# A change to a kernel

A Trainium2 kernel in raw Bass. Each change is traced through the code before it is run; then its result is given, and at the end why.

## The inputs

From the reference program:

~~~python
kernel_name = 'mk_adj_resnorm_d2_adj_r2_01cb90'
~~~

The reference program's inputs, by name, type and shape:

~~~text
x: float32 [128, 128, 128]
adj: float32 [128, 128]
L0_gnn_W1: float32 [256, 128]
L0_gnn_b1: float32 [256]
L0_gnn_g1: float32 [256]
L0_gnn_be1: float32 [256]
L0_gnn_W2: float32 [128, 256]
L0_gnn_b2: float32 [128]
L0_gnn_g2: float32 [128]
L0_gnn_be2: float32 [128]
L1_gnn_Wg0: float32 [128, 128]
L1_gnn_bg0: float32 [128]
L1_gnn_Wg1: float32 [128, 128]
L1_gnn_bg1: float32 [128]
L1_gnn_Wih: float32 [4, 512, 128]
L1_gnn_Whh: float32 [4, 512, 128]
L1_gnn_bih: float32 [4, 512]
L1_gnn_bhh: float32 [4, 512]
~~~

## The kernel

This version passes the check below. Parts that the changes do not touch are left out, as marked.

~~~python
from contextlib import ExitStack
from dataclasses import dataclass
import numpy as np
import concourse.bass as bass
from concourse import mybir
ALU = mybir.AluOpType
ACT = mybir.ActivationFunctionType
AX_X = mybir.AxisListType.X
F32 = mybir.dt.float32
F16 = mybir.dt.float16
P = 128
BANK = 512
CB = BANK // P
GB = 2 * CB
EPS = 1e-5
W_SCALE = 16.0
AGG_SCALE = 16.0
I, F, G, O = range(4)
T_TILE = 16
@dataclass(frozen=True)
class Unit:
# ... lines 22 to 28 left out
    def last(self):
        return self.s == self.p - 1
    @property
    def kept(self):
        return self.p == 4 and self.last
# ... lines 34 to 57 left out
N_EARLY, N_GROUPED = 2 * 16, 28
# ... lines 59 to 70 left out
def late_units():
    order = [Unit(*(int(k) for k in word.split("."))) for word in LATE.split()]
    done = {Unit(1, n, 0) for n in range(N_EARLY)}
    for u in order:
# ... lines 75 to 77 left out
        done.add(u)
# ... lines 79 to 82 left out
UNITS = [Unit(1, n, 0) for n in range(N_EARLY)] + late_units()
NUMBER = {u: n for n, u in enumerate(UNITS)}
GATE0 = [sum(len(u.gates) for u in UNITS[:n]) for n in range(len(UNITS) + 1)]
PART0 = [sum(not u.first for u in UNITS[:n]) for n in range(len(UNITS) + 1)]
HALVES0 = [sum(not u.kept for u in UNITS[:n]) for n in range(len(UNITS) + 1)]
EARLY_RING, LATE_RING = 3, 6
def needs_before(n):
    u = UNITS[n]
    return UNITS[n - 1] in sources(u) or (not u.first and UNITS[n - 1] == Unit(u.p, u.tile, u.s - 1))
def halves_through(n):
    return HALVES0[n + 1]
def gate_bank(q):
    return q % EARLY_RING if q < GATE0[N_GROUPED] else (q - GATE0[N_GROUPED]) % LATE_RING
def gate_before(q):
    first = GATE0[N_GROUPED]
# ... lines 98 to 101 left out
N_SCALARE = 4
# ... lines 103 to 109 left out
def ln_slots():
    moves, lands, turns, stats, moments = {}, {}, {}, {}, {}
    end = len(UNITS) - 1
# ... lines 113 to 118 left out
    for tile in range(P // T_TILE):
        written = max(NUMBER[v] for v in sources(Unit(4, tile, 0)))
        if tile not in MOVED:
            wanted.append((max(written + 2, NUMBER[Unit(4, tile, 0)]), tile))
            continue
# ... lines 124 to 133 left out
            places.append((at, (tile, r)))
            free[tile in MOVED] = at + 1
    for at, piece in sorted(places):
        if piece[1] == 3 or piece[0] not in MOVED:
            put(turns, at, piece)
        put(stats, at + 1, piece)
        if piece[1] >= 2:
            put(moments, at + 1, (piece[0], 0 if piece[1] == 2 else 3))
    return moves, lands, turns, stats, moments
MOVES, LANDS, TURNS, STATS, MOMENTS = ln_slots()
def in_order(table):
    return [piece for n in sorted(table) for piece in table[n]]
MOVE_ORDER, TURN_ORDER, STAT_ORDER, MOMENT_ORDER = (in_order(t) for t in (MOVES, TURNS, STATS, MOMENTS))
assert MOVE_ORDER == in_order(LANDS)
TAIL = MOMENTS[len(UNITS) - 1]
# ... lines 149 to 154 stand in the diff
    parts = {}
    for n in sorted(MOMENTS):
        for piece in MOMENTS[n]:
            if piece in POOLED:
                for k, r in enumerate(moment_rows(piece)):
                    later = (0, 1, 3)[k] if piece[0] + 1 in MOVED else 0
                    parts.setdefault(n + later, []).append((piece, r))
    return parts
def write_slots():
    slots = {}
    move_of = {tile: n for n in MOVES for tile in MOVES[n]}
    for n in sorted(MOMENTS):
        for tile, r in MOMENTS[n]:
            at = n + (3 if r == 3 else 4)
            if r == 0 and move_of.get(tile + 2, at) <= n + 7:
# ... lines 170 to 175 left out
def resnorm_gnn_kernel(nc, x, adj, W1, b1, g1, be1, W2, b2, g2, be2,
# ... lines 177 to 183 left out
    PERIODS = Wih.shape[0]
    NG = 4 * PERIODS
    TILES = P // T_TILE
# ... lines 187 to 190 left out
    with ExitStack() as ctx:
        def sb(name, shape, dt=F32):
            return ctx.enter_context(nc.sbuf_tensor(name, shape, dt))
        def sem(name):
            return ctx.enter_context(nc.semaphore(name))
        ident = sb("ident", [P, P])
# ... lines 197 to 239 left out
        x1_tile = [half.rearrange("p k (t n) -> p (k t) n", n=P) for half in
                   [ring[:, 2 * k:2 * k + 2, :] for k in range(3)] + [slots[:, 10 + 2 * k:12 + 2 * k, :] for k in range(3)]]
        X1_RING = len(x1_tile)
# ... lines 243 to 248 left out
        for n, (p, k) in enumerate((p, k) for p, count in CELLS.items() for k in range(count)):
# ... lines 250 to 256 left out
        RELUS = 4
# ... lines 258 to 263 left out
        w12_rows = blocks[:, 28:32, :]
# ... lines 265 to 280 left out
        end_mv = sb("end_mv", [P, TILES, 5, 4 * CB])
        ps = ctx.enter_context(nc.psum_tensor("ps", [P, 8, BANK], F32))
        OUT = (2, 3, 4, 5)
        U0, Z, H0, U1, GNN = (3, 4), (5, 6), (7, 3), (4, 5), (6, 7)
        TURN = 6
        N_BLOCKED_GROUP = GROUPS - 2
        ld_adj, ld_w12, ld_wg, ld_vec, ld_bg = (
            sem(f"ld_{n}") for n in ("adj", "w12", "wg", "vec", "bg"))
        ld_lstm = [sem(f"ld_lstm{job}") for job in range(W_JOBS)]
        consts_done, prep_pe, prep_dve, dinv_done = (
            sem(n) for n in ("consts_done", "prep_pe", "prep_dve", "dinv_done"))
        w_turned, w_hi_done, w_lo_done = sem("w_turned"), sem("w_hi_done"), sem("w_lo_done")
        x_loaded = [sem(f"x_loaded{k}") for k in range(4)]
        agg_summed, agg_hi_done, agg_lo_done = sem("agg_summed"), sem("agg_hi_done"), sem("agg_lo_done")
        chan_summed, chan_stored, chan_stats = sem("chan_summed"), sem("chan_stored"), sem("chan_stats")
        bn_moments, bn_rstd_done, bn_step, bn_ready = (
            sem("bn_moments"), sem("bn_rstd_done"), sem("bn_step"), sem("bn_ready"))
        ahead_done, eps_added = sem("ahead_done"), sem("eps_added")
        g2_done, counts_set = sem("g2_done"), sem("counts_set")
        relu_done, out_summed, out_stored, out_stats = (
            sem("relu_done"), sem("out_summed"), sem("out_stored"), sem("out_stats"))
        res_loaded = [sem(f"res_loaded{k}") for k in range(4)]
        x1_spilled = [sem(f"x1_spilled{k}") for k in range(4)]
        z_ready, z_turned, y_ready, y_stats, ln_var, ln_step, ln_rstd, ln_offset, x1_ready = (
            sem(n) for n in ("z_ready", "z_turned", "y_ready", "y_stats", "ln_var", "ln_step", "ln_rstd",
                             "ln_offset", "x1_ready"))
        x1_ready_too = sem("x1_ready_too")
        u0_summed, u0_copied = sem("u0_summed"), sem("u0_copied")
        h0_summed, h0_copied = sem("h0_summed"), sem("h0_copied")
        u1_summed, u1_copied = sem("u1_summed"), sem("u1_copied")
        gnn_summed, gnn_hi_done, gnn_lo_done = sem("gnn_summed"), sem("gnn_hi_done"), sem("gnn_lo_done")
        gate_summed, gate_done, cell_part, cell_done, tanh_done, hid_done, hi_done, lo_done = (
            sem(n) for n in ("gate_summed", "gate_done", "cell_part", "cell_done", "tanh_done", "hid_done",
                             "hi_done", "lo_done"))
        x1_loaded = [sem(f"x1_loaded{k}") for k in range(X1_RING)]
# ... lines 316 to 321 stand in the diff
        out_written = [sem(f"out_written{k}") for k in range(X1_RING)]
        def split_weights(job):
            if job < PERIODS:
                return wih[:, :, job * BANK:(job + 1) * BANK]
            return whh[:, :, (job - PERIODS) * BANK:(job - PERIODS + 1) * BANK]
        def wait(eng, semaphore, count):
            if not isinstance(count, int) or count > 0:
                eng.wait_ge(semaphore, count)
        def columns(buffer, u):
            if u.blocked:
                return buffer[:, 0:BANK].rearrange("k (q t b) -> k t q b", q=4, b=CB)
            if u.p == 1:
                return buffer[:, 0:BANK].rearrange("k (t b) -> k t b", b=CB)
            return buffer[:, 0:u.cols].rearrange("k (w b) -> k w b", b=B)
        def gate_columns(buffer, u):
# ... lines 337 to 345 left out
            return hist[:, part, u.times(), :]
        def unit_output(u, part):
            if u.blocked:
                t0 = 32 * (u.tile - N_GROUPED)
                return hist[:, part, t0:t0 + 32, B - 4 * CB:B].rearrange("k t (q b) -> k t q b", b=CB)
            if u.p == 1:
                return hist[:, part, :, u.tile * CB:(u.tile + 1) * CB]
            if u.last:
                return hist[:, part, u.times(), :]
            return columns(hid_bufs[u.p, u.tile % CELLS[u.p]][:, part, :], u)
        def unit_cell(n):
            u = UNITS[n]
            if u.p == 1:
                return acts[:, n % 2, G, :]
            return cell_bufs[u.p, u.tile % CELLS[u.p]][:, 0:u.cols]
# ... lines 361 to 367 stand in the diff
        def _(sp):
            sp.dma_start(adj_n[:], adj).then_inc(ld_adj, 16)
            def load_x(c, slot):
                wait(sp, agg_summed, c - 3)
                sp.dma_start(x_in[:, slot, :].rearrange("p (b d) -> p b d", b=CB),
                             x_rows[:, c * CB:(c + 1) * CB, :]).then_inc(x_loaded[slot], 16)
            for c in range(4):
                load_x(c, c)
            sp.dma_start(bg1_rows, bg1.rearrange("(a n) -> a n", a=1).broadcast_to([P, P])).then_inc(ld_bg, 16)
            sp.dma_start(wg0_sb[:], Wg0).then_inc(ld_wg, 16)
            sp.dma_start(wg1_sb[:], Wg1).then_inc(ld_wg, 16)
            def load_weights(job):
                rows = Wih[job] if job < PERIODS else Whh[job - PERIODS + 1]
                sp.dma_start(lstm_rows[:, 4 * job:4 * job + 4, :], rows.rearrange("(g p) d -> p g d", p=P))\
                    .then_inc(ld_lstm[job], 16)
            for c in range(4, CHUNKS):
                load_x(c, c % 4)
                if c in W_LOAD_AT:
                    load_weights(W_LOAD_AT.index(c))
            def load_residual(g):
                sp.dma_start(res[g % 4], x_rows[:, g * GB:(g + 1) * GB, :]).then_inc(res_loaded[g % 4], 16)
            def spill(g):
                sp.wait_ge(x1_ready, scaled_through(g))
                if g == 0:
                    sp.wait_ge(x1_ready_too, len(VECTOR_ROWS))
                sp.dma_start(x1_rows[:, g * GB:(g + 1) * GB, :], res[g % 4]).then_inc(x1_spilled[g % 4], 16)
            sp.wait_ge(chan_summed, H1 * CHUNKS)
            for g in range(4):
                load_residual(g)
            for g in range(GROUPS):
                spill(g)
                if 2 <= g < GROUPS - 2:
                    sp.wait_ge(x1_spilled[(g - 2) % 4], 16 * ((g - 2) // 4 + 1))
                    sp.wait_ge(u0_summed, 2 * (g - 1))
                    load_residual(g + 2)
            def load_x1(tile):
                sp.dma_start(x1_tile[tile % X1_RING], x1_dram[:, tile * T_TILE:(tile + 1) * T_TILE, :])\
                    .then_inc(x1_loaded[tile % X1_RING], 16)
            for k in range(4):
                sp.wait_ge(x1_spilled[k], 16 * (GROUPS // 4))
            sp.wait_ge(gnn_summed, 2 * GROUPS)
            sp.wait_ge(gate_done, GATE0[N_EARLY])
            for tile in range(X1_RING):
                load_x1(tile)
            def move_rows(tile):
                n = MOVE_ORDER.index(tile)
                for s, done in enumerate((hi_done, lo_done)):
                    sp.wait_ge(done, halves_through(max(NUMBER[v] for v in sources(Unit(4, tile, 0)))))
                    wait(sp, h_added, 16 * (2 * n - 1 + s) if n else 0)
                    for m in range(CB):
                        t = tile * T_TILE + 4 * m
                        sp.dma_start(h_rows[:, s, 3 * m:3 * m + 3, :],
                                     hist[:, s, t:t + 3, :].rearrange("p t b -> p (t b)"),
                                     transpose=True).then_inc(h_moved[s], 16)
            def write_rows(piece):
                if piece in BY_SCALARE:
# ... lines 424 to 429 stand in the diff
                sp.dma_start(
                    out[:, tile * T_TILE:(tile + 1) * T_TILE, :].rearrange(
                        "b (m r) d -> b m r d", r=4)[:, :, rows, :],
                    x1_tile[tile % X1_RING].rearrange("p (m r) d -> p m r d", r=4)[:, :, rows, :])\
                    .then_inc(out_written[tile % X1_RING], 16)
                if piece[1] == 3 and tile + X1_RING < TILES:
                    sp.wait_ge(out_written[tile % X1_RING], 32 * (tile // X1_RING + 1))
                    sp.wait_ge(h_added, 32 * (len(MOVED) - 1))
                    load_x1(tile + X1_RING)
            for n in range(N_EARLY, max(WRITES) + 1):
                for tile in MOVES.get(n, ()):
                    move_rows(tile)
                for piece in WRITES.get(n, ()):
                    write_rows(piece)
            for k in range(X1_RING):
                sp.wait_ge(out_written[k], 32 * len(range(k, TILES, X1_RING)))
        @block.gpsimd
        def _(pool):
            nc.gpsimd.memset(vec_rows, 0.0).then_inc(consts_done, 1)
            nc.gpsimd.memset(ident[:], 0.0).then_inc(consts_done, 1)
# ... lines 450 to 455 left out
            for m, fill in ((off_diagonal, 0.0), (ident, 1.0), (ident16, 1.0)):
# ... lines 457 to 467 left out
            for n, (g, b0, b1) in enumerate(LN_PIECES):
# ... lines 469 to 474 left out
                if n < N_SCALARE:
                    nc.gpsimd.tensor_tensor(mv[:, 2, b0:b1], mv[:, 1, b0:b1], mv[:, 4, b0:b1], ALU.mult)\
                        .then_inc(ln_offset, 1)
                    continue
                if n == N_SCALARE:
                    pool.wait_ge(x1_ready, scaled_through(1))
                for b in range(GB):
                    row = res[g % 4][:, b, :]
                    last = nc.gpsimd.tensor_scalar(row, row, mv[:, 1, b:b + 1], mv[:, 4, b:b + 1],
                                                   ALU.subtract, ALU.mult)
                last.then_inc(x1_ready, 1)
            def add_rows(tile, s):
                n = MOVE_ORDER.index(tile)
                rows = first_rows(x1_tile[tile % X1_RING])
                pool.wait_ge(x1_loaded[tile % X1_RING], 16 * (tile // X1_RING + 1))
                pool.wait_ge(h_moved[s], 16 * CB * (n + 1))
                wait(pool, h_added, 16 * (2 * n + s))
                nc.gpsimd.dma_start(rows, h_rows[:, s, :, :].rearrange("p (m r) d -> p m (r d)", r=3),
                                    accum_op=ALU.add).then_inc(h_added, 16)
            def raise_rows(piece):
                n = MOMENT_ORDER.index(piece)
                tile, rows = piece[0], moment_rows(piece)
                cols = slice(rows.start * CB, rows.stop * CB)
                mv = end_mv[:, tile, :, :]
# ... lines 499 to 505 stand in the diff
                        .then_inc(end_offset, 1)
            def scale_row(piece, r):
                n, tile = MOMENT_ORDER.index(piece), piece[0]
                mv = end_mv[:, tile, :, :]
                pool.wait_ge(end_step, 4 * (n + 1))
                pool.wait_ge(end_rstd, n + 1)
                for m in range(CB):
                    row = x1_tile[tile % X1_RING][:, 4 * m + r, :]
                    k = r * CB + m
                    last = nc.gpsimd.tensor_scalar(row, row, mv[:, 1, k:k + 1], mv[:, 4, k:k + 1],
                                                   ALU.subtract, ALU.mult)
                if r == moment_rows(piece).stop - 1:
                    last.then_inc(end_scaled, 1)
            for n in range(N_EARLY, len(UNITS)):
# ... lines 520 to 524 left out
                    if piece not in MOMENTS.get(n, ()):
                        scale_row(piece, r)
                for piece in MOMENTS.get(n, ()):
                    raise_rows(piece)
                    for part, r in PARTS.get(n, ()):
                        if part == piece:
                            scale_row(piece, r)
        @block.tensor
        def _(pe):
            def keep_busy(bank, times):
                for _ in range(times):
                    nc.tensor.matmul(ps[:, bank, 0:P], ones[:], ones[:], start=True, stop=True)
            pe.wait_ge(consts_done, N_CONSTS - 3)
            keep_busy(3, 3)
            pe.wait_ge(ld_adj, 16)
# ... lines 540 to 552 stand in the diff
                for b in range(CB):
                    last = nc.tensor.matmul(ps[:, c % 2, b * P:(b + 1) * P], x_in[:, c % 4, b * P:(b + 1) * P],
                                            ahatT[:], start=True, stop=True)
                last.then_inc(agg_summed, 1)
            def low(c, h):
                pe.wait_ge(agg_lo_done, c + 1)
                nc.tensor.matmul(ps[:, 2 + 2 * (c % 2) + h, :], w1T[:, 0, h * P:(h + 1) * P], aggT[:, c % 2, 1, :],
                                 start=False, stop=True).then_inc(chan_summed, 1)
            def channels(c):
                pe.wait_ge(agg_hi_done, c + 1)
                wait(pe, chan_stored, H1 * (c - 1))
                acc = [ps[:, 2 + 2 * (c % 2) + h, :] for h in range(H1)]
                hi = aggT[:, c % 2, 0, :]
                for h in range(H1):
                    cols = slice(h * P, (h + 1) * P)
                    nc.tensor.matmul(acc[h], w1T[:, 0, cols], hi, start=True, stop=False)
                    nc.tensor.matmul(acc[h], w1T[:, 1, cols], hi, start=False, stop=False)
                    if c == CHUNKS - 1:
                        low(c, h)
                if c < CHUNKS - 1:
                    for h in range(H1):
                        low(c, h)
            def turn_weights(job):
                pe.wait_ge(ld_lstm[job], 16)
                for j in range(4):
# ... lines 578 to 586 stand in the diff
                if c == 1:
                    pe.wait_ge(prep_dve, RS_STEP)
                if c + 1 < CHUNKS:
                    aggregate(c + 1)
                channels(c)
                if c == 0:
                    pe.wait_ge(ld_vec, 9 * 16)
                    nc.tensor.transpose(ps[:, 6, 0:P], vec_rows, ident[:]).then_inc(prep_pe, 1)
                if c == U1_BIAS_AT:
                    pe.wait_ge(prep_dve, MINUS_C_STEP)
                    pe.wait_ge(ld_wg, 32)
                    nc.tensor.matmul(ps[:, 6, 0:P], minus_c[:, 0, :], wg1_sb[:], start=True, stop=True)\
                        .then_inc(prep_pe, 1)
            pe.wait_ge(prep_dve, PREP_STEPS)
            pe.wait_ge(agg_lo_done, CHUNKS)
# ... lines 602 to 604 left out
            keep_busy(OUT[0], 7)
            def second_layer(c, h):
                if h == 0:
                    wait(pe, out_stored, c + 1 - len(OUT))
                pe.wait_ge(relu_done, RELU_ORDER.index((c, h)) + 1)
                last = nc.tensor.matmul(ps[:, OUT[c % 4], :], w2T[:, h, :], relu1[c % RELUS][:, h, :],
                                        start=(h == 0), stop=(h == H1 - 1))
                if h == H1 - 1:
                    last.then_inc(out_summed, 1)
# ... lines 614 to 619 left out
            keep_busy(H0[0], 8)
            def lstm_unit(n):
                u = UNITS[n]
# ... lines 623 to 629 left out
                def acc(j):
                    return gate_columns(ps[:, gate_bank(GATE0[n] + j), :], u)
                def high_inputs(j):
                    wait(pe, gate_done, gate_before(GATE0[n] + j) + 1)
# ... lines 634 to 640 left out
                def low_inputs(j):
                    last = nc.tensor.matmul(acc(j), weights(wih, j)[0], x_lo, start=False, stop=u.first)
                    if u.first:
                        last.then_inc(gate_summed, 1)
# ... lines 645 to 667 left out
                for j in range(2, len(u.gates)):
                    if n == len(UNITS) - 1 and j == 3:
# ... lines 670 to 676 left out
            def blocked_group(n, g):
                u = UNITS[n]
                def gate(j):
                    return gate_columns(ps[:, gate_bank(GATE0[n] + j), :], u)[:, g, :, :]
# ... lines 681 to 684 left out
                for j in range(len(u.gates)):
                    wait(pe, gate_done, gate_before(GATE0[n] + j) + 1)
# ... lines 687 to 689 left out
                for j in range(len(u.gates)):
                    last = nc.tensor.matmul(gate(j), weights(j, 0), lo, start=False, stop=True)
                    if g == 1:
                        last.then_inc(gate_summed, 1)
            def turn_z(g, busy=(0, 0)):
                for h in range(2):
# ... lines 696 to 701 left out
                    for b in range(CB):
                        last = nc.tensor.transpose(ps[:, Z[h], b * P:(b + 1) * P], z_slot(g)[:, h * CB + b, :],
                                                   ident[:])
                    last.then_inc(z_turned, 1)
                    keep_busy(H0[0], busy[h])
            def mix_u0(g):
                for h in range(2):
# ... lines 709 to 711 left out
                    for b in range(CB):
                        row = h * CB + b
                        if g == 0 and row in VECTOR_ROWS:
                            pe.wait_ge(x1_ready_too, VECTOR_ROWS.index(row) + 1)
                        elif g < 2:
                            pe.wait_ge(x1_ready, scaled_rows(g, row))
                        last = nc.tensor.matmul(ps[:, U0[h], b * P:(b + 1) * P], res[g % 4][:, h * CB + b, :],
                                                adjT[:], start=True, stop=True)
                    last.then_inc(u0_summed, 1)
# ... lines 721 to 727 left out
            def layer_u1(g):
                for h in range(2):
# ... lines 730 to 732 left out
                    for b in range(CB):
                        last = nc.tensor.matmul(ps[:, U1[h], b * P:(b + 1) * P], h0T[:, h * CB + b, :],
                                                wg1_sb[:], start=True, stop=True)
                    last.then_inc(u1_summed, 1)
            def mix_gnn(g):
                for h in range(2):
                    pe.wait_ge(u1_copied, 2 * g + h + 1)
                    if h == 0:
                        wait(pe, y_ready, 2 * min(g + 2, GROUPS - 1) + 2)
                    by_time = ps[:, GNN[h], :].rearrange("p (n b) -> p n b", b=CB)
                    for b in range(CB):
                        last = nc.tensor.matmul(by_time[:, :, b], u1[:, h * CB + b, :], adjT[:],
                                                start=True, stop=True)
                    last.then_inc(gnn_summed, 1)
            def sum_last_residual():
                tile, r = LAST
                pe.wait_ge(x1_loaded[tile % X1_RING], 16 * (tile // X1_RING + 1))
                pe.wait_ge(end_added, len(TURN_ORDER) - 2)
                pe.wait_ge(gate_done, GATE0[len(UNITS) - 1])
                rows = x1_tile[tile % X1_RING].rearrange("p (m r) d -> p r m d", r=4)[:, r, :, :]
                for m in (0, 2):
                    nc.tensor.matmul(last_acc(m, 2).rearrange("p (m d) -> p m d", d=P), ident[:], rows[:, m:m + 2, :],
                                     start=True, stop=False)
            def sum_last_hidden():
                n = len(UNITS) - 1
                pe.wait_ge(hid_done, n + 1)
                for m in range(CB):
                    done = nc.tensor.matmul(last_acc(m), acts[:, n % 2, O, m * P:(m + 1) * P], ident[:],
                                            start=False, stop=(m % 2 == 1))
                    if m % 2 == 1:
                        done.then_inc(last_summed, 1)
            def turn_h(tile, r):
                n = TURN_ORDER.index((tile, r))
                last = NUMBER[Unit(4, tile, 3)]
                if r == 3:
                    pe.wait_ge(hid_done, last + 1)
                else:
                    pe.wait_ge(lo_done, halves_through(max(NUMBER[v] for v in sources(Unit(4, tile, 0)))))
                wait(pe, end_added, n - 1)
                for m in range(CB):
                    t = tile * T_TILE + 4 * m + r
                    acc = ps[:, TURN + n % 2, m * P:(m + 1) * P]
                    if r == 3:
                        done = nc.tensor.transpose(acc, acts[:, last % 2, O, m * P:(m + 1) * P], ident[:])
                        continue
                    nc.tensor.matmul(acc, hist[:, 0, t, :], ident16[:], start=True, stop=False)
                    done = nc.tensor.matmul(acc, hist[:, 1, t, :], ident16[:], start=False, stop=True)
                done.then_inc(h_turned, 1)
# ... lines 781 to 806 left out
            for n in range(N_EARLY, len(UNITS)):
                lstm_unit(n)
                if n < len(UNITS) - 1:
# ... lines 810 to 814 left out
        def _(act):
            act.wait_ge(consts_done, N_CONSTS - 3)
            nc.scalar.activation(act_warm[:], ones[:, 0:1], ACT.Sigmoid)
            act.dma_start(w12_rows[:, 0:2, :], W1.rearrange("(j p) d -> p j d", p=P)).then_inc(ld_w12, 16)
            act.dma_start(w12_rows[:, 2:4, :].rearrange("p j d -> p (j d)"), W2).then_inc(ld_w12, 16)
# ... lines 820 to 829 left out
            def store_channels(c):
                for h in range(H1):
                    act.wait_ge(chan_summed, H1 * c + h + 1)
                    nc.scalar.activation(store[:, h, c * BANK:(c + 1) * BANK], ps[:, 2 + 2 * (c % 2) + h, :],
                                         ACT.Identity, bias=vec[:, VB1 + h:VB1 + h + 1],
                                         scale=1.0 / (AGG_SCALE * W_SCALE))\
                        .then_inc(chan_stored, 1)
            def weights_hi(job):
                act.wait_ge(w_turned, job + 1)
                nc.scalar.activation(split_weights(job)[:, 0, :], ps[:, W_BANK[job], :], ACT.Copy,
                                     scale=W_SCALE).then_inc(w_hi_done, 1)
# ... lines 841 to 849 left out
            def relu_half(c, h):
# ... lines 851 to 854 left out
                nc.scalar.activation(relu1[c % RELUS][:, h, :], store[:, h, c * BANK:(c + 1) * BANK], ACT.Relu,
                                     bias=bn_shift[:, h:h + 1], scale=bn_scale[:, h:h + 1])\
# ... lines 857 to 865 left out
            def gates(n, js=range(4)):
                u = UNITS[n]
                for j, gate in enumerate(u.gates):
                    if j not in js:
                        continue
                    q = GATE0[n] + j
                    act.wait_ge(gate_summed, q + 1)
                    if j == 0 and n >= 2:
                        before = UNITS[n - 2]
                        if before.kept:
                            act.wait_ge(h_turned, TURN_ORDER.index((before.tile, 3)) + 1)
# ... lines 877 to 879 left out
                    nc.scalar.activation(acts[:, n % 2, gate, 0:u.cols], ps[:, gate_bank(q), 0:u.cols],
                                         ACT.Tanh if gate == G else ACT.Sigmoid,
                                         bias=gate_bias[:, row:row + 1], scale=1.0 / W_SCALE)\
                        .then_inc(gate_done, 1)
            def tanh_cell(n):
                act.wait_ge(cell_done, n + 1)
                nc.scalar.activation(tanh_c[:, n % 2, 0:UNITS[n].cols], unit_cell(n), ACT.Tanh)\
                    .then_inc(tanh_done, 1)
            def affine_z(g, cols=slice(0, GCOLS)):
                z = slots[:, g, cols]
                nc.scalar.activation(z, z, ACT.Identity, bias=bn_shift[:, H1:H1 + 1],
                                     scale=bn_scale[:, H1:H1 + 1]).then_inc(z_ready, 1)
            def x1_scale(n):
                g, b0, b1 = LN_PIECES[n]
                act.wait_ge(ln_offset, n + 1)
                for b in range(b0, b1):
                    if g == 0 and b in VECTOR_ROWS:
                        continue
                    row = res[g % 4][:, b, :]
                    nc.scalar.activation(row, row, ACT.Identity, bias=ln_mv[:, g % 2, 2, b:b + 1],
                                         scale=ln_mv[:, g % 2, 4, b:b + 1]).then_inc(x1_ready, 1)
# ... lines 901 to 904 left out
            def hidden_hi(n):
                u = UNITS[n]
# ... lines 907 to 938 left out
                    hidden_hi(n)
            def end_scale(tile, r):
                piece = (tile, 3 if r == 3 else 0)
                act.wait_ge(end_offset, BY_SCALARE.index(piece) + 1)
                for m in range(CB):
                    row = x1_tile[tile % X1_RING][:, 4 * m + r, :]
                    k = r * CB + m
                    last = nc.scalar.activation(row, row, ACT.Identity, bias=end_mv[:, tile, 2, k:k + 1],
                                                scale=end_mv[:, tile, 4, k:k + 1])
                if r == moment_rows(piece).stop - 1:
                    last.then_inc(end_scaled_act, 1)
            for n in range(N_GROUPED, len(UNITS)):
                gates(n)
                tanh_cell(n)
                if n in SCALES:
# ... lines 954 to 959 stand in the diff
            def step(instruction):
                instruction.then_inc(prep_dve, 1)
                steps[0] += 1
            def link(instruction):
                step(instruction)
                dve.wait_ge(prep_dve, steps[0])
            rsum, deg, dinv = (small[:, k:k + 1] for k in (0, 3, 4))
            dve.wait_ge(consts_done, N_CONSTS - 2)
            dve.wait_ge(ld_adj, 16)
            link(nc.vector.tensor_tensor(tmp_pp[:], adj_n[:], off_diagonal[:], ALU.mult))
            link(nc.vector.reduce_sum(rsum, tmp_pp[:], AX_X))
            dve.wait_ge(prep_pe, 1)
            step(nc.vector.scalar_tensor_tensor(deg, ps[:, 1, 0:1], 1.0, rsum, ALU.add, ALU.add))
            assert steps[0] == DEG_STEP
            dve.wait_ge(consts_done, N_CONSTS)
            link(nc.vector.tensor_tensor(a_norm[:], adj_n[:], ident[:], ALU.add))
            dve.wait_ge(prep_pe, 2)
            step(nc.vector.tensor_copy(adjT[:], ps[:, 0, 0:P]))
            dve.wait_ge(dinv_done, 1)
            link(nc.vector.tensor_scalar(tmp_pp[:], a_norm[:], dinv, None, ALU.mult))
            assert steps[0] == SCALED_STEP
            dve.wait_ge(prep_pe, 3)
            step(nc.vector.tensor_scalar(ahatT[:], ps[:, 4, 0:P], dinv, AGG_SCALE, ALU.mult, ALU.mult))
            assert steps[0] == AHAT_STEP
            dve.wait_ge(prep_pe, 4)
            link(nc.vector.tensor_scalar(w1T[:, 0, :], ps[:, 7, 0:H1 * P], W_SCALE, None, ALU.mult))
            step(nc.vector.scalar_tensor_tensor(w1T[:, 1, :], ps[:, 7, 0:H1 * P], W_SCALE, w1T[:, 0, :],
                                                ALU.mult, ALU.subtract))
            assert steps[0] == W1T_STEP
            def agg_lo(c):
                dve.wait_ge(agg_hi_done, c + 1)
                nc.vector.tensor_tensor(aggT[:, c % 2, 1, :], ps[:, c % 2, :], aggT[:, c % 2, 0, :], ALU.subtract)\
# ... lines 992 to 994 left out
            dve.wait_ge(prep_pe, 5)
# ... lines 996 to 999 left out
            dve.wait_ge(prep_pe, 6)
            link(nc.vector.tensor_copy(vec[:], ps[:, 6, 0:P]))
            assert steps[0] == VEC_STEP
            for b in range(CB):
                step(nc.vector.tensor_scalar(minus_c[:, b, :], row_sums[:], vec[:, VBG0:VBG0 + 1], -1.0,
                                             ALU.mult, ALU.mult))
            assert steps[0] == MINUS_C_STEP
            step(nc.vector.tensor_tensor(gate_bias[:], vec[:, VIH:VIH + NG], vec[:, VHH:VHH + NG], ALU.add))
            def u1_biases():
                dve.wait_ge(ld_bg, 16)
                dve.wait_ge(prep_pe, 7)
                for b in range(CB):
                    step(nc.vector.tensor_tensor(u1_bias[:, b, :], bg1_rows, ps[:, 6, 0:P], ALU.subtract))
# ... lines 1013 to 1016 left out
            def aggregate_ahead(k):
# ... lines 1018 to 1026 left out
                nc.vector.tensor_scalar(entry[:, 2:3], entry[:, 2:3], float(AHEAD * BANK), EPS * B * P, ALU.mult,
                                        ALU.add).then_inc(eps_added, 1)
            def weights_lo(job):
                dve.wait_ge(w_hi_done, job + 1)
                parts = split_weights(job)
                nc.vector.scalar_tensor_tensor(parts[:, 1, :], ps[:, W_BANK[job], :], W_SCALE, parts[:, 0, :],
                                               ALU.mult, ALU.subtract).then_inc(w_lo_done, 1)
# ... lines 1034 to 1043 left out
            def minus_mean(k):
                dve.wait_ge(bn_moments, k + 1)
                mean = mean_var[:, k, 0:1]
                if k < H1:
                    step_done = nc.vector.scalar_tensor_tensor(minus_mean_g[:, k:k + 1], mean, -1.0,
                                                               vec[:, VG1 + k:VG1 + k + 1], ALU.mult, ALU.mult)
                else:
                    step_done = nc.vector.scalar_tensor_tensor(minus_mean_g[:, k:k + 1], mean, vec[:, VB2:VB2 + 1],
                                                               minus_g2[:], ALU.add, ALU.mult)
                step_done.then_inc(bn_step, 1)
            def batch_norm(k, gamma, beta):
                cols = slice(k, k + 1)
                dve.wait_ge(bn_rstd_done, k + 1)
                nc.vector.tensor_tensor(bn_scale[:, cols], vec[:, gamma:gamma + 1], bn_rstd[:, cols], ALU.mult)\
                    .then_inc(bn_ready, 1)
                dve.wait_ge(bn_step, k + 1)
                nc.vector.scalar_tensor_tensor(bn_shift[:, cols], minus_mean_g[:, cols], bn_rstd[:, cols],
                                               vec[:, beta:beta + 1], ALU.mult, ALU.add).then_inc(bn_ready, 1)
# ... lines 1062 to 1075 left out
            def store_out(c):
                nc.vector.tensor_scalar(store[:, 0, c * BANK:(c + 1) * BANK], ps[:, OUT[c % 4], :],
                                        vec[:, VB2:VB2 + 1], None, ALU.add).then_inc(out_stored, 1)
            for c in range(CHUNKS):
                out_statistics(c)
                if c == 1:
                    nc.vector.tensor_scalar(minus_g2[:], vec[:, VG2:VG2 + 1], -1.0, None, ALU.mult)\
# ... lines 1083 to 1093 left out
                if c in W_LO_AT:
                    weights_lo(W_LO_AT.index(c))
            for job in range(W_FIRST, W_JOBS - 1):
                weights_lo(job)
            def cell(n):
                u = UNITS[n]
                i, f, gg = (acts[:, n % 2, gate, 0:u.cols] for gate in (I, F, G))
                dve.wait_ge(gate_done, GATE0[n] + 2)
                if u.first:
                    nc.vector.tensor_tensor(unit_cell(n), i, gg, ALU.mult).then_inc(cell_done, 1)
                    return
                c = unit_cell(n)
                nc.vector.tensor_tensor(gg, i, gg, ALU.mult).then_inc(cell_part, 1)
                if n == len(UNITS) - 1:
                    end_moments(BY_SCALARE[1])
                dve.wait_ge(gate_done, GATE0[n] + 3)
                nc.vector.tensor_tensor(c, f, c, ALU.mult).then_inc(cell_part, 1)
                dve.wait_ge(cell_part, 2 * PART0[n] + 2)
                nc.vector.tensor_tensor(c, gg, c, ALU.add).then_inc(cell_done, 1)
            def hidden(n):
                u = UNITS[n]
                hid = acts[:, n % 2, O, 0:u.cols]
                dve.wait_ge(gate_done, GATE0[n + 1])
                dve.wait_ge(tanh_done, n + 1)
                nc.vector.tensor_tensor(hid, hid, tanh_c[:, n % 2, 0:u.cols], ALU.mult).then_inc(hid_done, 1)
            def hidden_hi(n):
                u = UNITS[n]
                dve.wait_ge(hid_done, n + 1)
                nc.vector.tensor_copy(unit_output(u, 0), columns(acts[:, n % 2, O, :], u)).then_inc(hi_done, 1)
            def hidden_lo(n):
                u = UNITS[n]
                dve.wait_ge(hi_done, halves_through(n))
                nc.vector.tensor_tensor(unit_output(u, 1), columns(acts[:, n % 2, O, :], u), unit_output(u, 0),
                                        ALU.subtract).then_inc(lo_done, 1)
            def residual(g, h):
# ... lines 1129 to 1131 left out
                nc.vector.tensor_tensor(y, ps[:, Z[h], :], y, ALU.add).then_inc(y_ready, 1)
            def moments(stats, mv, steps, steps_before, var_done, sign=1.0):
                (even, even_m2), (odd, odd_m2) = ((stats[:, :, k], stats[:, :, k + 1]) for k in (1, 4))
                diff, mean, m2, var = (mv[:, k, :] for k in range(4))
                nc.vector.tensor_tensor(diff, even, odd, ALU.subtract).then_inc(steps, 1)
                nc.vector.scalar_tensor_tensor(m2, even_m2, P * EPS, odd_m2, ALU.add, ALU.add).then_inc(steps, 1)
                dve.wait_ge(steps, steps_before + 1)
                nc.vector.scalar_tensor_tensor(mean, diff, -0.5 * sign, even, ALU.mult,
                                               ALU.add if sign > 0 else ALU.subtract).then_inc(steps, 1)
                nc.vector.scalar_tensor_tensor(var, diff, 0.25, diff, ALU.mult, ALU.mult).then_inc(steps, 1)
                dve.wait_ge(steps, steps_before + 4)
                nc.vector.scalar_tensor_tensor(var, m2, 1.0 / P, var, ALU.mult, ALU.add).then_inc(var_done, 1)
            def x1_moments(n):
# ... lines 1145 to 1151 left out
                moments(ln_stats[:, b0:b1, :], ln_mv[:, g % 2, :, b0:b1], ln_step, 4 * n, ln_var,
                        sign=-1.0 if n < N_SCALARE else 1.0)
            def x1_scale():
                dve.wait_ge(ln_rstd, 2)
                dve.wait_ge(ln_step, 8)
                for b in VECTOR_ROWS:
                    row = res[0][:, b, :]
                    nc.vector.tensor_scalar(row, row, ln_mv[:, 0, 1, b:b + 1], ln_mv[:, 0, 4, b:b + 1],
                                            ALU.add, ALU.mult).then_inc(x1_ready_too, 1)
# ... lines 1161 to 1164 left out
            def bias_u1(g, h):
                dve.wait_ge(u1_summed, 2 * g + h + 1)
                nc.vector.tensor_tensor(u1[:, h * CB:(h + 1) * CB, :].rearrange("p b n -> p (b n)"), ps[:, U1[h], :],
                                        turned[:, BANK:2 * BANK], ALU.add).then_inc(u1_copied, 1)
            def gnn_lo(g):
                for h in range(2):
                    dve.wait_ge(gnn_hi_done, 2 * g + h + 1)
                    nc.vector.scalar_tensor_tensor(gnn16(g)[:, 1, h, :], ps[:, GNN[h], :], 0.0,
                                                   gnn16(g)[:, 0, h, :], ALU.max, ALU.subtract)\
                        .then_inc(gnn_lo_done, 1)
            def end_add(tile, r):
                n = TURN_ORDER.index((tile, r))
                rows = x1_tile[tile % X1_RING].rearrange("p (m r) d -> p r m d", r=4)[:, r, :, :]
                dve.wait_ge(h_turned, n + 1)
                dve.wait_ge(x1_loaded[tile % X1_RING], 16 * (tile // X1_RING + 1))
                nc.vector.tensor_tensor(rows, ps[:, TURN + n % 2, :].rearrange("p (m d) -> p m d", m=CB), rows,
                                        ALU.add).then_inc(end_added, 1)
            def end_row_stats(tile, r):
                rows = x1_tile[tile % X1_RING].rearrange("p (m r) d -> p r m d", r=4)[:, r, :, :]
                if (tile, r) not in TURN_ORDER:
                    dve.wait_ge(h_added, 32 * (MOVE_ORDER.index(tile) + 1))
                elif (tile, r) != LAST:
                    dve.wait_ge(end_added, TURN_ORDER.index((tile, r)) + 1)
                for m in range(CB):
                    row = rows[:, m, :]
                    if (tile, r) == LAST:
                        dve.wait_ge(last_summed, 1 + m // 2)
                        row = last_acc(m)
                    nc.vector.bn_stats(end_stats[:, tile % 2, r, m, :], row).then_inc(end_stats_done, 1)
            def end_moments(piece):
                n = MOMENT_ORDER.index(piece)
                tile, rows = piece[0], moment_rows(piece)
                dve.wait_ge(end_stats_done, CB * (STAT_ORDER.index((tile, rows.stop - 1)) + 1))
# ... lines 1198 to 1213 stand in the diff
            residual(0, 1)
            x1_moments(1)
            residual(1, 0)
            residual(1, 1)
            x1_scale()
            x1_moments(2)
            x1_moments(3)
            relu_h0(0, 0)
            relu_h0(0, 1)
            for g in range(GROUPS):
                if g + 2 < GROUPS:
                    residual(g + 2, 0)
                    residual(g + 2, 1)
                if g > 0:
                    relu_h0(g, 0)
# ... lines 1229 to 1249 left out
            end = len(UNITS) - 1
            for n in range(N_GROUPED, len(UNITS)):
# ... lines 1252 to 1255 left out
                if delayed and not UNITS[n - 1].kept:
                    hidden_lo(n - 1)
                if n < end:
                    for tile, r in STATS.get(n, ()):
                        if (tile, r) in TURN_ORDER:
# ... lines 1261 to 1269 left out
                if not UNITS[n].kept:
                    hidden_hi(n)
                if n == end - 1:
                    end_row_stats(*BY_SCALARE[1])
            end_row_stats(*TAIL[0])
            end_moments(TAIL[0])
            end_row_stats(*LAST)
            end_moments(LAST)
            end_scale(*LAST)
# ... lines 1279 to 1308 left out
~~~

## The check

Each version is built for the chip and then run in the instruction-level simulator with its race detector on. The run must end, and the outputs must be finite and agree with the reference within bounds. A version can fail by a data race, a semaphore race, a deadlock, NaN or inf, wrong values, a read of memory that it has not written, or a refusal by the build. The simulator fills memory that was never written with NaN and refuses most reads of bytes that still belong to an earlier tile.

## Change 1, to the kernel above

~~~diff
--- before.py
+++ after.py
@@ -149,6 +149,7 @@
 LAST = TAIL[-1]
 BY_SCALARE, BY_VECTOR = [(6, 0), (5, 3), (6, 3)], [LAST]
 assert MOMENT_ORDER[-3:] == BY_SCALARE[1:] + [LAST]
+BY_ACT = 3
 POOLED = [piece for piece in MOMENT_ORDER if piece not in BY_SCALARE and piece not in BY_VECTOR]
 SCALES = {max(n for n in STATS if (6, 2) in STATS[n]) + 2 + r: (6, r) for r in range(3)}
 def scale_slots():
@@ -316,6 +317,7 @@
         h_moved = [sem(f"h_moved{s}") for s in range(2)]
         h_added = sem("h_added")
         end_offset, end_scaled_act, last_summed = sem("end_offset"), sem("end_scaled_act"), sem("last_summed")
+        last_row_scaled = sem("last_row_scaled")
         h_turned, end_added, end_stats_done, end_step, end_var, end_rstd, end_scaled, tail_scaled = (
             sem(n) for n in ("h_turned", "end_added", "end_stats_done", "end_step", "end_var", "end_rstd",
                              "end_scaled", "tail_scaled"))
@@ -361,7 +363,7 @@
         def first_rows(buffer):
             return buffer.rearrange("p (m r) n -> p m (r n)", r=4)[:, :, 0:3 * P]
         def last_acc(m, count=1):
-            bank = TURN + TURN_ORDER.index(LAST) % 2 if m < 2 else gate_bank(GATE0[len(UNITS) - 1] - 1)
+            bank = TURN + TURN_ORDER.index(LAST) % 2 if m // 2 != BY_ACT // 2 else gate_bank(GATE0[len(UNITS) - 1] - 1)
             return ps[:, bank, m * P:(m + count) * P]
         block = ctx.enter_context(nc.Block())
         @block.sync
@@ -424,6 +426,7 @@
                     sp.wait_ge(end_scaled_act, BY_SCALARE.index(piece) + 1)
                 elif piece in BY_VECTOR:
                     sp.wait_ge(tail_scaled, BY_VECTOR.index(piece) + 1)
+                    sp.wait_ge(last_row_scaled, 1)
                 else:
                     sp.wait_ge(end_scaled, POOLED.index(piece) + 1)
                 tile, rows = piece[0], slice(moment_rows(piece).start, moment_rows(piece).stop)
@@ -499,7 +502,7 @@
                 pool.wait_ge(end_var, n + 1)
                 nc.gpsimd.tensor_tensor(mv[:, 4, cols], mv[:, 3, cols], minus_half[:, 0:CB * len(rows)], ALU.pow)\
                     .then_inc(end_rstd, 1)
-                if piece in BY_SCALARE:
+                if piece in BY_SCALARE or piece == LAST:
                     pool.wait_ge(end_step, 4 * (n + 1))
                     pool.wait_ge(end_rstd, n + 1)
                     nc.gpsimd.tensor_tensor(mv[:, 2, cols], mv[:, 1, cols], mv[:, 4, cols], ALU.mult)\
@@ -540,13 +543,9 @@
             nc.tensor.matmul(ps[:, 1, 0:1], adj_n[:], ones[:, 0:1], start=True, stop=True).then_inc(prep_pe, 1)
             pe.wait_ge(consts_done, N_CONSTS)
             nc.tensor.transpose(ps[:, 0, 0:P], adj_n[:], ident[:]).then_inc(prep_pe, 1)
-            keep_busy(3, 5)
+            keep_busy(3, 2)
             pe.wait_ge(prep_dve, SCALED_STEP)
             nc.tensor.transpose(ps[:, 4, 0:P], tmp_pp[:], ident[:]).then_inc(prep_pe, 1)
-            pe.wait_ge(ld_w12, 32)
-            for j in range(4):
-                last = nc.tensor.transpose(ps[:, 7, j * P:(j + 1) * P], w12_rows[:, j, :], ident[:])
-            last.then_inc(prep_pe, 1)
             def aggregate(c):
                 pe.wait_ge(x_loaded[c % 4], 16 * (c // 4 + 1))
                 wait(pe, agg_lo_done, c - 1)
@@ -578,9 +577,13 @@
                     last = nc.tensor.transpose(ps[:, W_BANK[job], j * P:(j + 1) * P],
                                                lstm_rows[:, job * 4 + j, :], ident[:])
                 last.then_inc(w_turned, 1)
-            keep_busy(3, 1)
+            keep_busy(3, 2)
             pe.wait_ge(prep_dve, AHAT_STEP)
             aggregate(0)
+            pe.wait_ge(ld_w12, 32)
+            for j in range(4):
+                last = nc.tensor.transpose(ps[:, 7, j * P:(j + 1) * P], w12_rows[:, j, :], ident[:])
+            last.then_inc(prep_pe, 1)
             nc.tensor.matmul(ps[:, 5, 0:P], ones[:], adjT[:], start=True, stop=True).then_inc(prep_pe, 1)
             pe.wait_ge(prep_dve, W1T_STEP)
             for c in range(CHUNKS):
@@ -954,6 +957,12 @@
                     end_scale(*SCALES[n])
             for piece in BY_SCALARE[1:]:
                 end_scale(*piece)
+            tile, r = LAST
+            k = r * CB + BY_ACT
+            act.wait_ge(end_offset, len(BY_SCALARE) + 1)
+            nc.scalar.activation(x1_tile[tile % X1_RING][:, 4 * BY_ACT + r, :], last_acc(BY_ACT), ACT.Identity,
+                                 bias=end_mv[:, tile, 2, k:k + 1], scale=end_mv[:, tile, 4, k:k + 1])\
+                .then_inc(last_row_scaled, 1)
         @block.vector
         def _(dve):
             steps = [0]
@@ -1198,16 +1207,18 @@
                 cols = slice(rows.start * CB, rows.stop * CB)
                 moments(end_stats[:, tile % 2, :, :, :].rearrange("p r m s -> p (r m) s")[:, cols, :],
                         end_mv[:, tile, :, cols], end_step, 4 * n, end_var,
-                        sign=-1.0 if piece in BY_SCALARE else 1.0)
+                        sign=-1.0 if piece in BY_SCALARE or piece == LAST else 1.0)
             def end_scale(tile, r):
                 n = MOMENT_ORDER.index((tile, r))
                 dve.wait_ge(end_step, 4 * (n + 1))
                 dve.wait_ge(end_rstd, n + 1)
                 for m in range(CB):
+                    if m == BY_ACT:
+                        continue
                     row = x1_tile[tile % X1_RING][:, 4 * m + r, :]
                     k = r * CB + m
                     last = nc.vector.tensor_scalar(row, last_acc(m), end_mv[:, tile, 1, k:k + 1],
-                                                   end_mv[:, tile, 4, k:k + 1], ALU.subtract, ALU.mult)
+                                                   end_mv[:, tile, 4, k:k + 1], ALU.add, ALU.mult)
                 last.then_inc(tail_scaled, 1)
             residual(0, 0)
             x1_moments(0)
~~~

### Trace

1. The hunks, in order.
- `BY_ACT = 3`: a new constant, an index `m` in 0..3 (`CB = BANK // P` = 4).
- A new semaphore `last_row_scaled`.
- `last_acc`: the bank test `m < 2` becomes `m // 2 != BY_ACT // 2`; PSUM bank 6 or 7, or a gate bank.
- `write_rows`: the Sync queue also waits `last_row_scaled >= 1` for `LAST`.
- `raise_rows`: GpSimd also writes `mv[:, 2, cols]` for `LAST` and increments `end_offset`.
- TensorE prologue: `keep_busy(3, 5)` becomes 2; the four transposes into bank 7 and the `ld_w12` wait are removed.
- TensorE: `keep_busy(3, 1)` becomes 2; the same block returns after `aggregate(0)`, incrementing `prep_pe`.
- ScalarE tail: one activation reads `last_acc(3)` and rows 2 and 4 of `end_mv`, writes one row of `x1_tile`, increments `last_row_scaled`.
- VectorE: `sign=-1.0` for `LAST`; `end_scale` skips `m == 3` and uses `ALU.add`.

2. Banks of `last_acc`. `BY_ACT // 2` = 1. For m = 0, 1: `0 != 1` is true, so the bank is `TURN + ... % 2`, 6 or 7. For m = 2, 3 the test is false, so the bank is `gate_bank(GATE0[len(UNITS) - 1] - 1)`, one of 0..5 (`LATE_RING` = 6). The mapping equals the old `m < 2`. Call the second bank X: m = 2 occupies columns 256..383, m = 3 columns 384..511, all 128 partitions.

3. The moved transposes and `prep_pe`. Does the numbering shift? The increments in TensorE order: bank 1 matmul (1), bank 0 transpose (2), bank 4 transpose (3), bank 7 block (4), bank 5 matmul (5), `vec_rows` transpose (6), `minus_c` matmul (7). `aggregate(0)` increments `agg_summed` only. The block still sits between 3 and 5, so `dve.wait_ge(prep_pe, 4)` still guards the reads of `ps[:, 7, 0:H1 * P]`. Can the move close a cycle? TensorE waits `prep_dve >= AHAT_STEP`, which VectorE gives after `prep_pe >= 3`. `aggregate(0)` waits `x_loaded[0] >= 16`, a DMA issued by Sync with `wait(sp, agg_summed, -3)` skipped. `ld_w12 >= 32` comes from two ScalarE-queue DMAs at the head of that stream. `W1T_STEP` is awaited only after the block. No cycle forms. `aggregate(0)` writes bank 0, last read by the `adjT` copy, a step counted before `AHAT_STEP`. `keep_busy` writes bank 3 only. The removed block's single wait travels with it.

4. The arithmetic. With `sign=-1.0`, `mean = diff * 0.5 - even` = -(even + odd)/2, the negated mean. VectorE computes `(x + (-mean)) * rstd` with `ALU.add`, correct. `var` uses `diff` and `m2`, which carry no sign. GpSimd writes row 2 as `mv[1] * mv[4]` = -mean·rstd, and ScalarE computes `x * rstd + (-mean·rstd)`, the same value. Row 2 held `m2`, read by the last `var` instruction, whose increment of `end_var` GpSimd awaits with `pool.wait_ge(end_var, n + 1)`; the overwrite is ordered. For r = 3, `cols` = 12..15 and `k = 3 * 4 + 3` = 15 lies inside. All GpSimd operands are in SBUF; ScalarE may read PSUM.

5. Counts. `end_offset` gets three increments for `BY_SCALARE` and now one for `LAST`, which the assert `MOMENT_ORDER[-3:] == BY_SCALARE[1:] + [LAST]` puts last. `len(BY_SCALARE) + 1` = 4 is met only by that increment. The printed GpSimd loop runs `raise_rows(piece)` for every piece of `MOMENTS.get(n, ())` up to `len(UNITS) - 1`, which covers `TAIL` and `LAST`. `tail_scaled` now rides on m = 2, the last instruction of the loop, still one increment. Sync waits on both `tail_scaled >= 1` and `last_row_scaled >= 1` before the output DMA, so both writers are covered. `last_row_scaled` has one increment and one wait.

6. Is ScalarE's read of `last_acc(3)` after TensorE's write? The chain: `sum_last_hidden` increments `last_summed` at m = 1 and m = 3; `end_row_stats(LAST)` waits `last_summed >= 2` for m = 2, 3; `end_moments` waits `end_stats_done` for all four; `end_var`, then `end_rstd`, then `end_offset` = 4, then the ScalarE wait. The same chain orders it after the `bn_stats` reads of bank X. The write to `x1_tile` row `4 * 3 + 3` = 15 follows TensorE's read of that row in `sum_last_residual`, issued before those matmuls; the Trainium skill (PSUM — Partial Sum Buffer) states that matmuls complete in program order. VectorE writes rows 3, 7, 11, disjoint from 15. ScalarE's preceding `end_scale` calls touch tiles 5 and 6 and other bytes. These suspicions close.

7. ScalarE against VectorE on bank X. VectorE's `end_scale(*LAST)` waits `end_step >= 4 * (n + 1)` and `end_rstd >= n + 1`, then issues three `tensor_scalar`: m = 0 and m = 1 read bank 6 or 7, m = 2 reads bank X. ScalarE waits `end_offset >= 4`, which GpSimd gives one instruction after `end_rstd`, then reads bank X, columns 384..511. Does anything order the m = 2 read against ScalarE's read? VectorE never waits on `last_row_scaled` or `end_offset`. ScalarE never waits on `tail_scaled`. Both streams are released by the same `end_rstd` increment: VectorE reaches m = 2 after two short instructions, ScalarE starts after one short GpSimd multiply. Only Sync joins them, afterwards. The Trainium skill (PSUM — Partial Sum Buffer) states that two engines on one bank and quadrant at once collide, ScalarE read against VectorE read included, even on disjoint columns, and that colliding readers get wrong data. Both reads span all four quadrants of bank X. Before the change VectorE alone read both m = 2 and m = 3. The pair is unordered.

8. Does step 2's rewrite separate them? The test groups m by `m // 2`, so m = 2 stays with m = 3 in bank X; `sum_last_residual` writes `last_acc(2, 2)` as one 256-column output in one bank, so the two rows share it by construction. The conflict stands.

9. Weighing. Counts, values, legality and the moved prologue block all close on printed lines. One fault remains: VectorE's read of `last_acc(2)` and ScalarE's read of `last_acc(3)` hit the same PSUM bank with no semaphore between them, a gap in the ordering that exists on every schedule. The Trainium skill does not say whether the detector counts a read against a read on disjoint columns, or whether it needs actual overlap in time; that leaves room for a pass. The forecast is a PSUM bank conflict reported as a data race at the tail of the kernel.

Verdict before the run: it fails with a data race (chance of passing: 24 in 100).

### Result

The version failed with a data race.

~~~text
PsumBankConflict: PSUM bank conflict (core 0): Activation READ(ps) and the earlier DVE READ(ps) both use PSUM bank 0, partitions 0-31, and nothing orders them: the earlier instruction is DVE instruction #1373 and engine Activation is only synchronized with DVE instructions through #1370.
Prior Instruction I-9918 : DVE TensorScalarPtr out=[dt.float32@ring_set+3456:[[6144, 128], [1, 128]]] in=[dt.float32@ps_set+256:[[4096, 128], [1, 128]], dt.float32@end_mv_set+590:[[640, 128], [1, 1]], dt.float32@end_mv_set+638:[[640, 128], [1, 1]]] op0=AluOpType.add reverse0=False op1=AluOpType.mult reverse1=False apply_transpose=False is_tensor_scalar_addr=False is_scalar_tensor_tensor=False is_tensor_tensor_scan=False negate_second_output=False  update:S[tail_scaled]++1
Current Instruction I-7288 : ACT Activation wait:S[end_offset]>=4 out=[dt.float32@ring_set+3968:[[6144, 128], [1, 128]]] in=[dt.float32@ps_set+384:[[4096, 128], [1, 128]], dt.float32@end_mv_set+607:[[640, 128], [1, 1]], dt.float32@end_mv_set+639:[[640, 128], [1, 1]], 0] func=ActivationFunctionType.Identity  update:S[last_row_scaled]++1
~~~

## Trying a fix

Step 7 found this fault. DVE #1373, `ps_set+256`, is the `last_acc(2)` read; the Activation at `ps_set+384`, released by `end_offset>=4`, reads `last_acc(3)`. Both use bank 0, and ScalarE is ordered only through #1370. It needs a wait on the m = 2 read.

~~~diff
--- before.py
+++ after.py
@@ -426,5 +426,5 @@
                     sp.wait_ge(end_scaled_act, BY_SCALARE.index(piece) + 1)
                 elif piece in BY_VECTOR:
-                    sp.wait_ge(tail_scaled, BY_VECTOR.index(piece) + 1)
+                    sp.wait_ge(tail_scaled, (CB - 1) * (BY_VECTOR.index(piece) + 1))
                     sp.wait_ge(last_row_scaled, 1)
                 else:
@@ -961,4 +961,5 @@
             k = r * CB + BY_ACT
             act.wait_ge(end_offset, len(BY_SCALARE) + 1)
+            act.wait_ge(tail_scaled, 1)
             nc.scalar.activation(x1_tile[tile % X1_RING][:, 4 * BY_ACT + r, :], last_acc(BY_ACT), ACT.Identity,
                                  bias=end_mv[:, tile, 2, k:k + 1], scale=end_mv[:, tile, 4, k:k + 1])\
@@ -1213,12 +1214,12 @@
                 dve.wait_ge(end_step, 4 * (n + 1))
                 dve.wait_ge(end_rstd, n + 1)
-                for m in range(CB):
+                for m in sorted(range(CB), key=lambda m: m // 2 != BY_ACT // 2):
                     if m == BY_ACT:
                         continue
                     row = x1_tile[tile % X1_RING][:, 4 * m + r, :]
                     k = r * CB + m
-                    last = nc.vector.tensor_scalar(row, last_acc(m), end_mv[:, tile, 1, k:k + 1],
-                                                   end_mv[:, tile, 4, k:k + 1], ALU.add, ALU.mult)
-                last.then_inc(tail_scaled, 1)
+                    nc.vector.tensor_scalar(row, last_acc(m), end_mv[:, tile, 1, k:k + 1],
+                                            end_mv[:, tile, 4, k:k + 1], ALU.add, ALU.mult)\
+                        .then_inc(tail_scaled, 1)
             residual(0, 0)
             x1_moments(0)
~~~

VectorE now takes m = 2, 0, 1 and increments `tail_scaled` each time. ScalarE waits for the first increment, so the shared-bank reads are ordered; m = 0 and 1 use the other bank. Sync waits for all three, plus `last_row_scaled`. Later increments come from the same engine after the counted one, and no wait forms a cycle. The remaining risk is a left-out use of `tail_scaled` or a hidden second fault. Chance of passing: 91 in 100.

The patched version passed the check.

The run confirms that the new order is enough for the check, which found no second fault behind the first; the patched version was not run on a chip. The patch cures the fault: the m = 2 read now finishes before ScalarE reads m = 3. It gives up only the overlap of those two reads. ScalarE's row may still run beside VectorE's m = 0 and m = 1, in the other bank.

## Why change 1 failed

The rule comes from the Trainium skill (PSUM — Partial Sum Buffer): two engines must not access one bank and quadrant at once, reads of disjoint columns included. Before the change, `end_scale` read all four rows of `last_acc` on VectorE, so one engine's queue kept the reads of the gate bank apart.

On a chip, by that page, an overlap raises `PSUM_COLLISION` and corrupts reads; not run.

The trace in hindsight. Step 7 decided it, naming the exact pair; step 8 confirmed the shared bank. One statement in step 3 is false as written: "`keep_busy` writes bank 3 only". That holds for the two edited calls; `keep_busy(OUT[0], 7)` writes bank 2 and `keep_busy(H0[0], 8)` bank 7. Step 4's r = 3 for `LAST` rested on left-out lines; `end_mv_set+607` = 7 × 80 + 2 × 16 + 15 confirms k = 15. Step 7's "never waits" covered printed lines alone; the message confirms that the order was missing. The result settles step 9's doubts: a read against a read on disjoint columns counts, and the message cites missing order, not overlap in time. The trace named no second fault, and the patched version showed none.

To carry over. When part of a PSUM evacuation moves to a second engine, compute the bank of every slice each engine reads. Where the two engines share a bank and quadrant, their accesses must be ordered by semaphores, directly or through another engine, or split into separate banks or quadrants, even when both only read disjoint columns.
